# Masked attention, two graph attention layers and an edge network, batched

A Trainium2 kernel in Tile, and a series of changes to it. Each change is traced through the code, then its result is given.

Each batch item passes through three generators: `first` (masked multi-head attention and a second attention layer), `second` (two `gat` calls and the edge-network operands) and `third` (the output layer), while `edges` runs the pairwise Gelu messages. `body` calls `together`, which advances `edges` one step per trip and interleaves `third` of the previous item, `second` of the next and `first` of the one after, in that order, at rates set by their yield counts. TensorE writes matmuls and transposes into PSUM, with three `pt` slots shared by `first`, `second` and `third` and separate pools for `up` and `agg`. ScalarE and VectorE empty PSUM into SBUF tiles, most of whose tags have one slot, and GpSimd does masks, products and bf16 splits. Tile supplies the semaphores, and a tile gets its slot at its first write, in code order within its tag.

## The inputs

The reference program's inputs, by name, type and shape:

~~~text
x: float32 [64, 256, 128]
adj: float32 [64, 256, 256]
L0_gnn_Wq: float32 [128, 128]
L0_gnn_bq: float32 [128]
L0_gnn_Wk: float32 [128, 128]
L0_gnn_bk: float32 [128]
L0_gnn_Wv: float32 [128, 128]
L0_gnn_bv: float32 [128]
L0_gnn_Wo: float32 [128, 128]
L0_gnn_bo: float32 [128]
L1_gnn_W_pre: float32 [128, 128]
L1_gnn_a_snd: float32 [128]
L1_gnn_a_rec: float32 [128]
L2_gnn_W0: float32 [128, 128]
L2_gnn_a_src0: float32 [4, 32]
L2_gnn_a_dst0: float32 [4, 32]
L2_gnn_W1: float32 [128, 128]
L2_gnn_a_src1: float32 [4, 32]
L2_gnn_a_dst1: float32 [4, 32]
L3_gnn_W1: float32 [256, 128]
L3_gnn_b1: float32 [128]
L3_gnn_g1: float32 [128]
L3_gnn_be1: float32 [128]
L3_gnn_W2: float32 [256, 128]
L3_gnn_b2: float32 [128]
L3_gnn_g2: float32 [128]
L3_gnn_be2: float32 [128]
~~~

## The kernel

This version passes the check below.

~~~python
from contextlib import ExitStack
import concourse.bass as bass
import concourse.tile as tile
from concourse import mybir
from concourse.masks import make_identity
from concourse._compat import with_exitstack
F32 = mybir.dt.float32
BF16 = mybir.dt.bfloat16
AF = mybir.ActivationFunctionType
ALU = mybir.AluOpType
AX = mybir.AxisListType
P = 128
D = 128
N = 256
NB = N // P
HEADS = 8
HD = D // HEADS
RG, HG = 4, HEADS // 4
K = 4
KD = D // K
I8, J16, JG = 8, 16, 16
HALF, R, GQ = 2, 4, 4
HRG = HALF * R * GQ
SEGS = HALF * R
ROW_I = 3 * J16
ROW_S = ROW_I + 3 * I8
ROWS = ROW_S + 9 * GQ
PAD = 24
LAG = 4
EPS = 1e-5
SLOPE = 0.2
BIG = 1e30
@with_exitstack
def gnn_stack_kernel(
    ctx: ExitStack,
    tc: tile.TileContext,
    x, adj, Wq, bq, Wk, bk, Wv, bv, Wo, bo, W_pre, a_snd, a_rec,
    W0, a_src0, a_dst0, W1, a_src1, a_dst1,
    L3W1, L3b1, L3g1, L3be1, L3W2, L3b2, L3g2, L3be2,
    out,
):
    nc = tc.nc
    V, S, G, T = nc.vector, nc.scalar, nc.gpsimd, nc.tensor
    NBATCH = x.shape[0]
    const = ctx.enter_context(tc.tile_pool(name="const", bufs=1))
    big = ctx.enter_context(tc.tile_pool(name="big", bufs=2))
    work = ctx.enter_context(tc.tile_pool(name="work", bufs=1))
    small = ctx.enter_context(tc.tile_pool(name="small", bufs=2))
    edge = ctx.enter_context(tc.tile_pool(name="edge", bufs=2))
    dram = ctx.enter_context(tc.tile_pool(name="dram", bufs=1, space=bass.MemoryType.DRAM))
    psum_u = ctx.enter_context(tc.tile_pool(name="psum_u", bufs=2, space=bass.MemoryType.PSUM))
    psum = ctx.enter_context(tc.tile_pool(name="psum", bufs=3, space=bass.MemoryType.PSUM))
    psum_a = ctx.enter_context(tc.tile_pool(name="psum_a", bufs=1, space=bass.MemoryType.PSUM))
    def ct(shape, name):
        return const.tile(shape, F32, tag=name, name=name)
    def pt():
        return psum.tile([P, 512], F32, tag="pt", name="pt")
    def load(src, name):
        t = ct(list(src.shape), name)
        nc.sync.dma_start(t, src)
        return t
    def load_row(src, name):
        t = ct([P, D], name)
        nc.sync.dma_start(t, src[None, :].to_broadcast([P, D]))
        return t
    def load_col(src, name):
        t = ct([P, 1], name)
        nc.sync.dma_start(t, src[:, None])
        return t
    ident = ct([P, P], "ident")
    make_identity(nc, ident)
    ident_b = const.tile([P, P], BF16, tag="ident_b", name="ident_b")
    V.tensor_copy(ident_b, ident)
    ones = ct([P, N], "ones")
    V.memset(ones, 1.0)
    m_half = ct([P, NB], "m_half")
    V.memset(m_half, -0.5)
    eps_c = ct([P, 1], "eps")
    V.memset(eps_c, EPS)
    def load_t(src, name):
        raw = work.tile([P, P], F32, tag="wraw", name="wraw", bufs=2)
        nc.sync.dma_start(raw, src)
        p = pt()
        T.transpose(p[:, :P], raw, ident)
        t = ct([P, P], name) if name else work.tile([P, P], F32, tag="wraw", name="wraw_t", bufs=2)
        V.tensor_copy(t, p[:, :P])
        return t
    def by_heads(src, bias, first, name):
        p = load_t(src, None)
        t = ct([P, HG, RG * 32], name)
        V.memset(t, 0.0)
        V.tensor_copy(t.rearrange("p a (r c) -> p (a r) c", c=32)[:, :, 1:1 + HD],
                      p.rearrange("p (h d) -> p h d", d=HD))
        c = ct([P, HG], name + "_b")
        V.memset(c, 0.0)
        for h in range(HEADS):
            a, r = divmod(h, RG)
            V.memset(c[32 * r:32 * r + 1, a:a + 1], first)
            nc.sync.dma_start(c[32 * r + 1:32 * r + 1 + HD, a:a + 1], bias[h * HD:(h + 1) * HD][:, None])
        return t, c
    wq_p, bq_p = by_heads(Wq, bq, 0.0, "wq")
    wk_p, bk_p = by_heads(Wk, bk, -1.0, "wk")
    wv_t, wo_t = load_t(Wv, "wv"), load_t(Wo, "wo")
    va = ct([P, NB, HEADS, 32], "va")
    V.memset(va, 0.0)
    V.memset(va[:, :, :, 0:1], 1.0)
    tiny = ct([P, 32], "tiny")
    V.memset(tiny, 0.0)
    V.memset(tiny[:, 0:1], 1e-8)
    mx_p = ct([P, NB, HG, RG, 32], "mx_p")
    V.memset(mx_p, 0.0)
    bv_r, bo_r = load_row(bv, "bv"), load_row(bo, "bo")
    wpre = load(W_pre, "wpre")
    arec = load_col(a_rec, "arec")
    asnd_c = load_col(a_snd, "asnd_c")
    asnd = ct([P, P], "asnd")
    V.tensor_copy(asnd, asnd_c.to_broadcast([P, P]))
    head_rows = ct([P, HEADS], "head_rows")
    V.memset(head_rows, 1.0)
    G.affine_select(out=head_rows, in_=head_rows, compare_op=ALU.is_ge, fill=0.0,
                    base=0, pattern=[[-HD, HEADS]], channel_multiplier=1)
    G.affine_select(out=head_rows, in_=head_rows, compare_op=ALU.is_ge, fill=0.0,
                    base=HD - 1, pattern=[[HD, HEADS]], channel_multiplier=-1)
    eye = work.tile([P, NB, N], F32, tag="mask", name="eye")
    V.memset(eye, 0.0)
    for nb in range(NB):
        V.tensor_copy(eye[:, nb, nb * P:(nb + 1) * P], ident)
    neg_eye = ct([P, NB, N], "neg_eye")
    V.tensor_scalar(neg_eye, eye, -1.0, None, op0=ALU.mult)
    low_eye = ct([P, NB, N], "low_eye")
    V.tensor_scalar(low_eye, eye, -3e38, None, op0=ALU.mult)
    def load_heads(a, name):
        t = ct([P, K], name)
        V.memset(t, 0.0)
        for k in range(K):
            nc.sync.dma_start(t[k * KD:(k + 1) * KD, k:k + 1], a[k, :][:, None])
        return t
    def gat_weights(W, a_src, a_dst, n):
        dst = load_heads(a_dst, f"dst{n}")
        dst_b = ct([P, K, P], f"dstb{n}")
        V.tensor_copy(dst_b, dst[:, :, None].to_broadcast([P, K, P]))
        return load(W, f"w{n}"), load_heads(a_src, f"src{n}"), dst_b
    gat0 = gat_weights(W0, a_src0, a_dst0, 0)
    gat1 = gat_weights(W1, a_src1, a_dst1, 1)
    w1a, w1b = load(L3W1[0:D, :], "w1a"), load(L3W1[D:2 * D, :], "w1b")
    w2a, w2b = load(L3W2[0:D, :], "w2a"), load(L3W2[D:2 * D, :], "w2b")
    b1_r, g1_r, be1_r = load_row(L3b1, "b1"), load_row(L3g1, "g1"), load_row(L3be1, "be1")
    b2_r, g2_r, be2_r = load_row(L3b2, "b2"), load_row(L3g2, "g2"), load_row(L3be2, "be2")
    def rows(r):
        return r[:, None, :].to_broadcast([P, NB, D])
    def stats(t):
        st = small.tile([P, NB, 6], F32, tag="st", name="st")
        mv = small.tile([P, NB, 2], F32, tag="mv", name="mv", bufs=4)
        for nb in range(NB):
            V.bn_stats(st[:, nb, :], t[:, nb, :])
            V.bn_aggr(mv[:, nb, :], st[:, nb, :])
        return mv
    def normalised(t, o):
        mv = stats(t)
        yield
        rs = small.tile([P, NB], F32, tag="rs", name="rs")
        V.tensor_scalar(rs, mv[:, :, 1], EPS, None, op0=ALU.add)
        G.tensor_tensor(rs, rs, m_half, op=ALU.pow)
        yield
        yield
        for nb in range(NB):
            V.tensor_scalar(o[:, nb, :], t[:, nb, :], mv[:, nb, 0:1], rs[:, nb:nb + 1],
                            op0=ALU.subtract, op1=ALU.mult)
        yield
    def transposed(t, o, func=AF.Copy):
        p = pt()
        for nb in range(NB):
            T.transpose(p[:, nb * P:(nb + 1) * P], t[:, nb, :], ident)
        yield
        S.activation(o, p[:, :N], func)
        yield
    def ln_relu_t(t, o=None):
        xn = work.tile([P, NB, D], F32, tag="xn", name="xn")
        yield from normalised(t, xn)
        if o is None:
            o = work.tile([P, N], F32, tag="hT", name="hT")
        yield from transposed(xn, o, AF.Relu)
        return o
    def mm(o, lhsT, rhs, start=True, stop=True):
        return T.matmul(o, lhsT=lhsT, rhs=rhs, start=start, stop=stop)
    def tokens(hT, w):
        p = pt().rearrange("p (a d) -> p a d", a=4)[:, :NB, :]
        for nb in range(NB):
            mm(p[:, nb, :], hT[:, nb * P:(nb + 1) * P], w)
        return p
    def shifted_exp(e):
        mx = small.tile([P, 8], F32, tag="mx", name="mx")
        V.tensor_reduce(mx, e, axis=AX.X, op=ALU.max)
        yield
        V.tensor_tensor(e, e, mx[:, :, None].to_broadcast([P, 8, N]), op=ALU.subtract)
        yield
        S.activation(e, e, AF.Exp)
        yield
    def rows_to_columns(e):
        eT = big.tile([P, NB, 8, P], F32, tag="eT", name="eT", bufs=1)
        for mb in range(NB):
            for h in range(0, 8, 4):
                p = pt()
                for j in range(4):
                    T.transpose(p[:, j * P:(j + 1) * P], e[:, h + j, mb * P:(mb + 1) * P], ident)
                yield
                S.activation(eT[:, mb, h:h + 4, :].rearrange("p a b -> p (a b)"), p, AF.Copy)
                yield
        return eT
    def weighted_sums(eT, values, width):
        pc = pt()[:, :8 * width].rearrange("p (h d) -> p h d", h=8)
        for h in range(8):
            for mb in range(NB):
                mm(pc[:, h, :], eT[:, mb, h, :], values(h, mb), start=mb == 0, stop=mb == NB - 1)
            if h % 2:
                yield
        return pc
    def mha(hT, ad, adT, xt):
        p = pt().rearrange("p (a n) -> p a n", a=HG)
        pk = pt().rearrange("p (a n) -> p a n", a=HG)
        for a in range(HG):
            mm(p[:, a], wq_p[:, a], hT)
            mm(pk[:, a], wk_p[:, a], hT)
        pv = tokens(hT, wv_t)
        mask, maskT = (work.tile([P, NB, N], BF16, tag=t, name=t) for t in ("mask0", "maskT0"))
        G.tensor_scalar(mask, ad, 0.0, -BIG, op0=ALU.is_equal, op1=ALU.mult)
        G.tensor_scalar(maskT, adT, 0.0, -BIG, op0=ALU.is_equal, op1=ALU.mult)
        yield
        qT = work.tile([P, HG, N], F32, tag="lo", name="qT")
        kT = work.tile([P, HG, N], F32, tag="mask", name="kT")
        for a in range(HG):
            V.tensor_scalar(qT[:, a], p[:, a], bq_p[:, a:a + 1], HD ** -0.5, op0=ALU.add, op1=ALU.mult)
            S.activation(kT[:, a], pk[:, a], AF.Identity, bias=bk_p[:, a:a + 1])
        for nb in range(NB):
            V.tensor_tensor(va[:, nb, :, 1:1 + HD], pv[:, nb, :].rearrange("p (h d) -> p h d", h=HEADS),
                            bv_r.rearrange("p (h d) -> p h d", h=HEADS), op=ALU.add)
        yield
        def scores(m, left, right, nb, r):
            p = pt().rearrange("p (a n) -> p a n", a=HG)
            rows_r = slice(32 * r, 32 * (r + 1))
            mm(p, ident_b, m[:, nb:nb + 1, :].to_broadcast([P, HG, N]), stop=False)
            for a in range(HG):
                mm(p[:, a], left[rows_r, a, nb * P:(nb + 1) * P], right[rows_r, a, :], start=False, stop=a == HG - 1)
            return p
        for nb in range(NB):
            for r in range(RG):
                ps = scores(mask, qT, kT, nb, r)
                yield
                V.tensor_reduce(mx_p[:, nb, :, r, 0], ps, axis=AX.X, op=ALU.max)
                yield
        pm = pt().rearrange("p (a n) -> p a n", a=HG)
        for nb in range(NB):
            for a in range(HG):
                T.transpose(pm[:, a, nb * P:(nb + 1) * P], mx_p[:, nb, a].rearrange("p r c -> p (r c)"), ident)
        yield
        V.tensor_tensor(qT, qT, pm, op=ALU.add)
        yield
        cn = work.tile([P, HG, N], F32, tag="mk", name="cn")
        for nb in range(NB):
            e, em = (big.tile([P, RG, HG, N], F32, tag=t, name=t, bufs=1) for t in ("e", "em"))
            for r in range(RG):
                S.activation(e[:, r], scores(maskT, kT, qT, nb, r), AF.Exp)
            yield
            for r in range(RG):
                G.tensor_tensor(em[:, r], e[:, r], adT[:, nb:nb + 1, :].to_broadcast([P, HG, N]), op=ALU.mult)
            yield
            pc = pt().rearrange("p (a n) -> p a n", a=HG)
            for a in range(HG):
                for r in range(RG):
                    mm(pc[32 * r:32 * (r + 1), a, :], tiny, e[:, r, a, :], stop=False)
                for r in range(RG):
                    mm(pc[32 * r:32 * (r + 1), a, :], va[:, nb, a * RG + r, :], em[:, r, a, :],
                       start=False)
                yield
            if nb == 0:
                S.activation(cn, pc, AF.Copy)
            else:
                V.tensor_tensor(cn, cn, pc, op=ALU.add)
            yield
        pn = pt().rearrange("p (b h c) -> p b h c", b=NB, h=HEADS)
        for nb in range(NB):
            for a in range(HG):
                T.transpose(pn[:, nb, a * RG:(a + 1) * RG].rearrange("p h c -> p (h c)"),
                            cn[:, a, nb * P:(nb + 1) * P], ident)
        yield
        z = small.tile([P, NB, HEADS], F32, tag="z", name="z")
        V.reciprocal(z, pn[:, :, :, 0])
        cx = work.tile([P, NB, D], F32, tag="gs", name="cx")
        for nb in range(NB):
            V.tensor_tensor(cx[:, nb].rearrange("p (h d) -> p h d", h=HEADS), pn[:, nb, :, 1:1 + HD],
                            z[:, nb, :, None].to_broadcast([P, HEADS, HD]), op=ALU.mult)
        yield
        cT = work.tile([P, N], F32, tag="cT", name="cT")
        yield from transposed(cx, cT)
        po = tokens(cT, wo_t)
        V.tensor_tensor(xt, xt, rows(bo_r), op=ALU.add)
        yield
        V.tensor_tensor(xt, xt, po, op=ALU.add)
        yield
    def attention(hT, adT, xt):
        gT = work.tile([P, N], F32, tag="gT", name="gT")
        p = pt()
        mm(p[:, :N], wpre, hT)
        mk = work.tile([P, NB, N], F32, tag="mk", name="mk")
        V.tensor_tensor(mk, adT, neg_eye, op=ALU.is_gt)
        off = work.tile([P, NB, N], F32, tag="mask", name="off")
        V.tensor_scalar(off, mk, 1.0, BIG, op0=ALU.subtract, op1=ALU.mult)
        yield
        S.activation(gT, p[:, :N], AF.Copy)
        yield
        pe = pt()
        mm(pe[:, :N], asnd, gT)
        for nb in range(NB):
            mm(pe[:, N + nb:N + nb + 1], gT[:, nb * P:(nb + 1) * P], arec)
        yield
        er = small.tile([P, NB], F32, tag="er", name="er")
        V.tensor_copy(er, pe[:, N:N + NB])
        lo = work.tile([P, NB, N], F32, tag="lo", name="lo")
        for nb in range(NB):
            V.tensor_scalar(lo[:, nb, :], pe[:, :N], er[:, nb:nb + 1], None, op0=ALU.add)
        yield
        V.scalar_tensor_tensor(lo, lo, SLOPE, lo, op0=ALU.mult, op1=ALU.max)
        V.tensor_tensor(lo, lo, off, op=ALU.add)
        yield
        mx = small.tile([P, NB], F32, tag="mx1", name="mx1")
        z = small.tile([P, NB], F32, tag="z1", name="z1")
        V.tensor_reduce(mx, lo, axis=AX.X, op=ALU.max)
        V.tensor_tensor(lo, lo, mx[:, :, None].to_broadcast([P, NB, N]), op=ALU.subtract)
        yield
        S.activation(lo, lo, AF.Exp)
        ph = tokens(hT, wpre)
        yield
        V.tensor_reduce(z, lo, axis=AX.X, op=ALU.add)
        V.reciprocal(z, z)
        V.tensor_tensor(lo, lo, mk, op=ALU.mult)
        gs = work.tile([P, NB, D], F32, tag="gs", name="gs")
        V.tensor_tensor(gs, ph, z[:, :, None].to_broadcast([P, NB, D]), op=ALU.mult)
        yield
        po = pt().rearrange("p (a d) -> p a d", a=4)[:, :NB, :]
        for sb in range(NB):
            for rb in range(NB):
                mm(po[:, sb, :], lo[:, rb, sb * P:(sb + 1) * P], gs[:, rb, :], start=rb == 0, stop=rb == NB - 1)
        yield
        V.tensor_tensor(xt, xt, po, op=ALU.add)
        yield
    def gat(hT, off, weights):
        W, src, dst_b = weights
        wT = work.tile([P, N], F32, tag="wT", name="wT")
        p = pt()
        mm(p[:, :N], W, hT)
        pw = tokens(hT, W)
        yield
        S.activation(wT, p[:, :N], AF.Copy)
        wa = work.tile([P, NB, K, KD + 1], F32, tag="wa", name="wa")
        V.memset(wa[:, :, :, KD:KD + 1], 1.0)
        for nb in range(NB):
            V.tensor_copy(wa[:, nb, :, :KD], pw[:, nb, :].rearrange("p (k d) -> p k d", k=K))
        yield
        pq = pt()
        for nb in range(NB):
            mm(pq[:, nb * K:(nb + 1) * K], wT[:, nb * P:(nb + 1) * P], src)
        yield
        sc = small.tile([P, NB * K], F32, tag="sc", name="sc")
        V.tensor_copy(sc, pq[:, :NB * K])
        e = big.tile([P, 8, N], F32, tag="eg", name="eg", bufs=1)
        for k in range(0, K, 2):
            ps = pt().rearrange("p (a b) -> p a b", a=2)
            for j in range(2):
                mm(ps[:, j, :], dst_b[:, k + j, :], wT)
            yield
            for nb in range(NB):
                V.tensor_tensor(e[:, nb * K + k:nb * K + k + 2, :], ps,
                                sc[:, nb * K + k:nb * K + k + 2, None].to_broadcast([P, 2, N]), op=ALU.add)
            yield
        V.scalar_tensor_tensor(e, e, SLOPE, e, op0=ALU.mult, op1=ALU.max)
        yield
        for nb in range(NB):
            V.tensor_tensor(e[:, nb * K:(nb + 1) * K, :], e[:, nb * K:(nb + 1) * K, :],
                            off[:, nb:nb + 1, :].to_broadcast([P, K, N]), op=ALU.add)
            yield
        yield from shifted_exp(e)
        eT = yield from rows_to_columns(e)
        pc = yield from weighted_sums(eT, lambda h, jb: wa[:, jb, h % K, :], KD + 1)
        z = small.tile([P, 8], F32, tag="z", name="zg")
        V.reciprocal(z, pc[:, :, KD])
        o = work.tile([P, NB, D], F32, tag="o", name="o")
        V.tensor_tensor(o.rearrange("p b (k d) -> p (b k) d", k=K), pc[:, :, :KD],
                        z[:, :, None].to_broadcast([P, 8, KD]), op=ALU.mult)
        ex = work.tile([P, NB, D], F32, tag="ex", name="ex")
        V.tensor_scalar(ex, o, 0.0, None, op0=ALU.min)
        yield
        S.activation(ex, ex, AF.Exp)
        yield
        V.tensor_scalar(ex, ex, 1.0, None, op0=ALU.subtract)
        V.scalar_tensor_tensor(o, o, 0.0, ex, op0=ALU.max, op1=ALU.add)
        yield
        return o
    def pair(shape, name, pool=const, dtype=F32):
        return [pool.tile(shape, dtype, tag=f"{name}{u}", name=f"{name}{u}") for u in range(2)]
    x1_, x2_, ad_, adT_ = (pair([P, NB, D], "x1"), pair([P, NB, D], "x2"),
                           pair([P, NB, N], "ad"), pair([P, NB, N], "adT"))
    hT3_, ag_ = pair([P, N], "hT3"), pair([P, HALF, D], "ag")
    adP_, rs_ = pair([P, HRG, JG], "adP"), pair([P, HRG, JG], "rsP")
    aj_d, bi_d = pair([3, N, D], "aj_d", dram, BF16), pair([3, N, D], "bi_d", dram, BF16)
    sd_d, var_d = pair([3, HRG * JG, P], "sd_d", dram, BF16), pair([N, N], "var_d", dram)
    mov_ = pair([P, JG, GQ, D], "mov", dtype=BF16)
    stat_ = pair([P, JG, P], "stat", dtype=BF16)
    rows16b = const.tile([J16, P], BF16, tag="rows16b", name="rows16b")
    V.tensor_copy(rows16b.rearrange("j (i k) -> j i k", i=I8), ident_b[0:J16, None, 0:J16].to_broadcast([J16, I8, J16]))
    rows8 = work.tile([I8, P], F32, tag="wraw", name="rows8", bufs=2)
    V.memset(rows8, 1.0)
    G.affine_select(out=rows8, in_=rows8, compare_op=ALU.is_ge, fill=0.0,
                    base=0, pattern=[[1, P]], channel_multiplier=-J16)
    G.affine_select(out=rows8, in_=rows8, compare_op=ALU.is_ge, fill=0.0,
                    base=J16 - 1, pattern=[[-1, P]], channel_multiplier=J16)
    rows8b = const.tile([I8, P], BF16, tag="rows8b", name="rows8b")
    V.tensor_copy(rows8b, rows8)
    def split3(src, parts, rest, eng):
        eng.tensor_copy(parts[0], src)
        eng.tensor_tensor(rest, src, parts[0], op=ALU.subtract)
        eng.tensor_copy(parts[1], rest)
        eng.tensor_tensor(rest, rest, parts[1], op=ALU.subtract)
        eng.tensor_copy(parts[2], rest)
    be3 = const.tile([P, 3, D], BF16, tag="be3", name="be3")
    be_rest = work.tile([P, D], F32, tag="wraw", name="be_rest", bufs=2)
    split3(be1_r, [be3[:, t, :] for t in range(3)], be_rest, V)
    be_d = dram.tile([3, D], BF16, tag="be_d", name="be_d")
    nc.sync.dma_start(be_d[None], be3[0:1])
    for mov, stat in zip(mov_, stat_):
        V.memset(mov, 0.0)
        for s in range(3):
            nc.sync.dma_start(stat[s * J16:(s + 1) * J16], rows16b[:, None, :].to_broadcast([J16, JG, P]))
            nc.sync.dma_start(stat[ROW_I + s * I8:ROW_I + (s + 1) * I8], rows8b[:, None, :].to_broadcast([I8, JG, P]))
            for g in range(GQ):
                row = ROW_S + (s * GQ + g) * 3
                nc.sync.dma_start(mov[row:row + 3, :, g, :], be_d[:, None, :].to_broadcast([3, JG, D]))
    wd_ = pair([P, PAD + GQ * JG * 32], "wd")
    for t in wd_:
        G.memset(t, 0.0)
    def by_pairs(dst, src):
        for k in range(I8):
            nc.sync.dma_start(dst[k * J16:(k + 1) * J16],
                              src[k * HRG:(k + 1) * HRG, :].rearrange("h (j g) -> j h g", g=JG))
    def first(b, u):
        xt, ad, adT = x1_[u], ad_[u], adT_[u]
        nc.sync.dma_start(xt, x[b].rearrange("(a p) d -> p a d", p=P))
        nc.sync.dma_start(ad, adj[b].rearrange("(a p) m -> p a m", p=P))
        yield
        p = pt()
        for nb in range(NB):
            for mb in range(NB):
                T.transpose(p[:, mb * N + nb * P:mb * N + (nb + 1) * P], ad[:, nb, mb * P:(mb + 1) * P], ident)
        S.activation(adT.rearrange("p a n -> p (a n)"), p, AF.Copy)
        hT = yield from ln_relu_t(xt)
        yield from mha(hT, ad, adT, xt)
        hT = yield from ln_relu_t(xt)
        yield from attention(hT, adT, xt)
    def second(b, u):
        xt, ad, x2, hT3, rs = x1_[u], ad_[u], x2_[u], hT3_[u], rs_[u]
        by_pairs(adP_[u], adj[b])
        off = work.tile([P, NB, N], F32, tag="off", name="off2")
        V.tensor_tensor(off, ad, low_eye, op=ALU.is_gt)
        V.tensor_scalar(off, off, 1.0, BIG, op0=ALU.subtract, op1=ALU.mult)
        yield
        hT = yield from ln_relu_t(xt, work.tile([P, N], F32, tag="hT2", name="hT2"))
        g1 = yield from gat(hT, off, gat0)
        g1T = work.tile([P, N], F32, tag="hT2", name="g1T")
        yield from transposed(g1, g1T)
        g2 = yield from gat(g1T, off, gat1)
        V.tensor_tensor(x2, xt, g2, op=ALU.add)
        yield from ln_relu_t(x2, hT3)
        cen = []
        for w, bias in ((w1a, None), (w1b, b1_r)):
            pm = tokens(hT3, w)
            yield
            m = work.tile([P, NB, D], F32, tag="m", name="m", bufs=2)
            if bias is None:
                V.tensor_copy(m, pm)
            else:
                V.tensor_tensor(m, pm, rows(bias), op=ALU.add)
            mv = stats(m)
            for nb in range(NB):
                V.tensor_scalar(m[:, nb, :], m[:, nb, :], mv[:, nb, 0:1], None, op0=ALU.subtract)
            cen.append(m)
            yield
        cj, ci = cen
        rest = work.tile([P, NB, D], F32, tag="xn", name="rest")
        for c, dst in ((cj, aj_d[u]), (ci, bi_d[u])):
            sc = work.tile([P, NB, D], F32, tag="scl", name="scl")
            V.tensor_tensor(sc, c, rows(g1_r), op=ALU.mult)
            parts = work.tile([P, 3, NB, D], BF16, tag="parts", name="parts", bufs=2)
            split3(sc, [parts[:, s] for s in range(3)], rest, G)
            for s in range(3):
                nc.sync.dma_start(dst[s].rearrange("(a p) d -> p a d", p=P), parts[:, s])
            yield
        cjT = work.tile([P, N], F32, tag="cjT", name="cjT")
        ciT = work.tile([P, N], F32, tag="ciT", name="ciT")
        yield from transposed(cj, cjT)
        yield from transposed(ci, ciT)
        sj = work.tile([P, N], F32, tag="sj", name="sj")
        si = work.tile([P, N], F32, tag="si", name="si")
        S.activation(sj, cjT, AF.Square)
        S.activation(si, ciT, AF.Square)
        V.tensor_scalar(ciT, ciT, 2.0, None, op0=ALU.mult)
        yield
        pg = pt().rearrange("p (a n) -> p a n", a=NB)
        for ib in range(NB):
            cols = slice(ib * P, (ib + 1) * P)
            mm(pg[:, ib, :], ones[:, :P], sj, stop=False)
            mm(pg[:, ib, :], si[:, cols], ones, start=False, stop=False)
            mm(pg[:, ib, :], ciT[:, cols], cjT, start=False)
        yield
        vr = work.tile([P, NB, N], F32, tag="vr", name="vr")
        V.tensor_scalar(vr, pg, 1.0 / D, 0.0, op0=ALU.mult, op1=ALU.max)
        nc.sync.dma_start(var_d[u].rearrange("(a p) n -> p a n", p=P), vr)
        vp = work.tile([P, HRG, JG], F32, tag="vp", name="vp")
        by_pairs(vp, var_d[u])
        yield
        vpf, rsf = vp.rearrange("p a b -> p (a b)"), rs.rearrange("p a b -> p (a b)")
        S.activation(vpf, vpf, AF.Sqrt, bias=eps_c)
        V.reciprocal(rsf, vpf)
        sd3 = work.tile([P, 3, HRG * JG], BF16, tag="sd3", name="sd3")
        sd_rest = work.tile([P, HRG * JG], F32, tag="off", name="sd_rest")
        split3(vpf, [sd3[:, s] for s in range(3)], sd_rest, G)
        yield
        sdT = work.tile([P, 3, HRG * JG], BF16, tag="sdT", name="sdT")
        for s in range(3):
            p = psum.tile([P, 512], BF16, tag="pt", name="ptb")
            for k in range(4):
                T.transpose(p[:, k * P:(k + 1) * P], sd3[:, s, k * P:(k + 1) * P], ident_b)
            yield
            S.activation(sdT[:, s, :], p, AF.Copy)
            nc.sync.dma_start(sd_d[u][s].rearrange("(k q) p -> q k p", q=P),
                              sdT[:, s, :].rearrange("q (k p) -> q k p", k=4))
            yield
    def load_segment(u, hr):
        mov, stat = mov_[hr % 2], stat_[hr % 2]
        for s in range(3):
            if hr < 2:
                nc.sync.dma_start(mov[s * J16:(s + 1) * J16],
                                  aj_d[u][s].rearrange("(j k) d -> j k d", k=JG)[:, :, None, :]
                                  .to_broadcast([J16, JG, GQ, D]))
            row = ROW_I + s * I8
            nc.sync.dma_start(mov[row:row + I8].rearrange("i k g d -> i k (g d)"),
                              bi_d[u][s].rearrange("(i h) d -> i (h d)", i=I8)
                              [:, None, hr * GQ * D:(hr + 1) * GQ * D].to_broadcast([I8, JG, GQ * D]))
            row = ROW_S + s * GQ * 3
            src = sd_d[u][s].rearrange("(a g k) p -> a g (k p)", g=GQ, k=JG)[hr]
            nc.sync.dma_start(stat[row:row + GQ * 3].rearrange("r k p -> r (k p)"),
                              src[:, None, :].to_broadcast([GQ, 3, JG * P]))
    def edges(b, u, last=False):
        rs, adP = rs_[u], adP_[u]
        agg = psum_a.tile([P, HALF, D], F32, tag="agg", name="agg")
        steps = SEGS * JG // 2
        msgs = {}
        def columns(hr):
            G.tensor_tensor(wd_[hr % 2][:, PAD:].rearrange("p (n c) -> p n c", c=32)[:, :, :I8],
                            adP[:, hr * GQ:(hr + 1) * GQ, :].rearrange("p g k -> p (g k)")[:, :, None]
                            .to_broadcast([P, GQ * JG, I8]),
                            head_rows[:, None, :].to_broadcast([P, GQ * JG, I8]), op=ALU.mult)
        def arguments(t):
            hr, k = divmod(t, JG // 2)
            up = psum_u.tile([P, 2, GQ, D], F32, tag="up", name="up")
            for q in range(2):
                mm(up[:, q], stat_[hr % 2][0:ROWS, 2 * k + q, :], mov_[hr % 2][0:ROWS, 2 * k + q])
            if t % 2 == 0:
                msgs[t // 2] = edge.tile([P, 2, 2, GQ, D], F32, tag="ms", name="ms", bufs=3)
            ms = msgs[t // 2]
            scale = rs[:, hr * GQ:(hr + 1) * GQ, 2 * k:2 * k + 2].rearrange("p g q -> p q g")
            V.tensor_tensor(ms[:, t % 2], up, scale[:, :, :, None].to_broadcast([P, 2, GQ, D]), op=ALU.mult)
            if t % 2:
                S.activation(ms.rearrange("p a b c d -> p (a b c d)"), ms.rearrange("p a b c d -> p (a b c d)"), AF.Gelu)
        def reduce(t):
            hr, k = divmod(t, JG // 2)
            half, r = divmod(hr, R)
            for q in range(2):
                for g in range(GQ):
                    c = PAD + (g * JG + 2 * k + q) * 32 - I8 * r
                    mm(agg[g * 32:(g + 1) * 32, half, :], wd_[hr % 2][:, c:c + 32], msgs[t // 2][:, t % 2, q, g, :],
                       start=r == 0 and k == 0 and q == 0, stop=r == R - 1 and k == JG // 2 - 1 and q == 1)
        columns(0)
        load_segment(u, 1)
        yield
        for t in range(steps + LAG):
            if t < steps:
                nxt = t // (JG // 2) + 1
                if t % (JG // 2) == JG // 4 and nxt < SEGS:
                    columns(nxt)
                if t % (JG // 2) == 0 and 2 <= nxt < SEGS:
                    load_segment(u, nxt)
                if t == (SEGS - 1) * (JG // 2) and not last:
                    load_segment(1 - u, 0)
                arguments(t)
            if t >= LAG:
                reduce(t - LAG)
            yield
        S.activation(ag_[u], agg, AF.Copy)
        yield
    def third(b, u):
        xt, hT3, ag = x2_[u], hT3_[u], ag_[u]
        yield
        aT = work.tile([P, N], F32, tag="aT", name="aT")
        p = pt()
        for h in range(HALF):
            T.transpose(p[:, h * P:(h + 1) * P], ag[:, h, :], ident)
        yield
        for h in range(HALF):
            S.activation(aT.rearrange("p (i h r g) -> p h g r i", i=I8, h=HALF, r=R)[:, h],
                         p[:, h * P:(h + 1) * P].rearrange("p (g r i) -> p g r i", g=GQ, r=R), AF.Copy)
        yield
        pu = pt().rearrange("p (a d) -> p a d", a=4)[:, :NB, :]
        for nb in range(NB):
            ns = slice(nb * P, (nb + 1) * P)
            mm(pu[:, nb, :], hT3[:, ns], w2a, stop=False)
            mm(pu[:, nb, :], aT[:, ns], w2b, start=False)
        yield
        uu = work.tile([P, NB, D], F32, tag="uu", name="uu")
        V.tensor_tensor(uu, pu, rows(b2_r), op=ALU.add)
        un = work.tile([P, NB, D], F32, tag="un", name="un")
        yield from normalised(uu, un)
        V.tensor_tensor(un, un, rows(g2_r), op=ALU.mult)
        V.tensor_tensor(un, un, rows(be2_r), op=ALU.add)
        V.tensor_tensor(un, un, xt, op=ALU.add)
        nc.sync.dma_start(out[b].rearrange("(a p) d -> p a d", p=P), un)
    def run(steps):
        n = 0
        for _ in steps:
            n += 1
        return n
    def together(main, n_main, others):
        done = [0] * len(others)
        for i in range(n_main):
            next(main, None)
            for k, (gen, n, lo, hi) in enumerate(others):
                while i >= lo and done[k] * (hi - lo) < (i + 1 - lo) * n and done[k] <= n:
                    next(gen, None)
                    done[k] += 1
        run(main)
        for gen, *_ in others:
            run(gen)
    assert NBATCH % 2 == 0 and NBATCH >= 6
    n_steps = SEGS * JG // 2 + LAG
    n_first = run(first(0, 0))
    gen = second(0, 0)
    n_second = run(gen)
    run(first(1, 1))
    load_segment(0, 0)
    def body(b, u, before=True, one=True, two=True):
        others = []
        if before:
            others.append((third(b - 1, 1 - u), 8, 2, 14))
        if one:
            others.append((second(b + 1, 1 - u), n_second, 0, (SEGS - 2) * JG // 2))
        if two:
            others.append((first(b + 2, u), n_first, 0, SEGS * JG // 2))
        together(edges(b, u, last=not one), n_steps, others)
    body(0, 0, before=False)
    body(1, 1)
    with tc.For_i(2, NBATCH - 2, 2) as i:
        for u in range(2):
            body(i + u, u)
    body(NBATCH - 2, 0, two=False)
    body(NBATCH - 1, 1, one=False, two=False)
    run(third(NBATCH - 1, 1))
_INS = ['x', 'adj', 'L0_gnn_Wq', 'L0_gnn_bq', 'L0_gnn_Wk', 'L0_gnn_bk', 'L0_gnn_Wv', 'L0_gnn_bv',
        'L0_gnn_Wo', 'L0_gnn_bo', 'L1_gnn_W_pre', 'L1_gnn_a_snd', 'L1_gnn_a_rec',
        'L2_gnn_W0', 'L2_gnn_a_src0', 'L2_gnn_a_dst0', 'L2_gnn_W1', 'L2_gnn_a_src1', 'L2_gnn_a_dst1',
        'L3_gnn_W1', 'L3_gnn_b1', 'L3_gnn_g1', 'L3_gnn_be1', 'L3_gnn_W2', 'L3_gnn_b2', 'L3_gnn_g2',
        'L3_gnn_be2']
def kernel(**inputs):
    import numpy as _np
    import concourse.bacc as _bacc
    import concourse.tile as _tile
    from concourse import mybir as _mybir
    from concourse.bass_utils import run_bass_kernel_spmd as _run
    nc = _bacc.Bacc("TRN2", target_bir_lowering=False, num_devices=1)
    arrays, args = {}, []
    for name in _INS:
        a = _np.ascontiguousarray(inputs[name])
        arrays[f"in_{name}_dram"] = a
        args.append(nc.dram_tensor(f"in_{name}_dram", a.shape, _mybir.dt.from_np(a.dtype), kind="ExternalInput").ap())
    shape = tuple(inputs["x"].shape)
    args.append(nc.dram_tensor("out_0_dram", shape, _mybir.dt.float32, kind="ExternalOutput").ap())
    with _tile.TileContext(nc) as tc:
        gnn_stack_kernel(tc, *args)
    r = _run(nc, [arrays], core_ids=[0])
    return r.results[0]["out_0_dram"]
~~~

## The check

Each version is built for the chip and then run in the instruction-level simulator with its race detector on. The run must end, and the outputs must be finite and agree with the reference within bounds. A version can fail by a data race (a PSUM bank conflict among them), a semaphore race, a deadlock, NaN or inf, wrong values, a read of memory that it has not written, or a refusal by the build. The simulator fills memory that was never written with NaN and refuses most reads of bytes that still belong to an earlier tile. Tile gives a tile its slot at its first write; tiles of one tag take their slots in the order in which the code first writes them, while other ready work may be reordered; a deadlock over slots is found when the kernel is built.

## Change 1, to the kernel above

~~~diff
--- before.py
+++ after.py
@@ -226,8 +226,8 @@
         G.tensor_scalar(mask, ad, 0.0, -BIG, op0=ALU.is_equal, op1=ALU.mult)
         G.tensor_scalar(maskT, adT, 0.0, -BIG, op0=ALU.is_equal, op1=ALU.mult)
         yield
-        qT = work.tile([P, HG, N], F32, tag="lo", name="qT")
-        kT = work.tile([P, HG, N], F32, tag="mask", name="kT")
+        qT = work.tile([P, HG, N], F32, tag="qT", name="qT")
+        kT = work.tile([P, HG, N], F32, tag="kT", name="kT")
         for a in range(HG):
             V.tensor_scalar(qT[:, a], p[:, a], bq_p[:, a:a + 1], HD ** -0.5, op0=ALU.add, op1=ALU.mult)
             S.activation(kT[:, a], pk[:, a], AF.Identity, bias=bk_p[:, a:a + 1])
@@ -240,7 +240,7 @@
             rows_r = slice(32 * r, 32 * (r + 1))
             mm(p, ident_b, m[:, nb:nb + 1, :].to_broadcast([P, HG, N]), stop=False)
             for a in range(HG):
-                mm(p[:, a], left[rows_r, a, nb * P:(nb + 1) * P], right[rows_r, a, :], start=False, stop=a == HG - 1)
+                mm(p[:, a], left[rows_r, a, nb * P:(nb + 1) * P], right[rows_r, a, :], start=False)
             return p
         for nb in range(NB):
             for r in range(RG):
@@ -255,15 +255,16 @@
         yield
         V.tensor_tensor(qT, qT, pm, op=ALU.add)
         yield
-        cn = work.tile([P, HG, N], F32, tag="mk", name="cn")
-        for nb in range(NB):
-            e, em = (big.tile([P, RG, HG, N], F32, tag=t, name=t, bufs=1) for t in ("e", "em"))
+        cn = work.tile([P, HG, N], F32, tag="cn", name="cn")
+        for nb in range(NB):
+            e, em = (big.tile([P, RG, HG, N], F32, tag=t, name=t, bufs=1) for t in ("e", "eT"))
             for r in range(RG):
-                S.activation(e[:, r], scores(maskT, kT, qT, nb, r), AF.Exp)
-            yield
-            for r in range(RG):
+                ps = scores(maskT, kT, qT, nb, r)
+                yield
+                S.activation(e[:, r], ps, AF.Exp)
+                yield
                 G.tensor_tensor(em[:, r], e[:, r], adT[:, nb:nb + 1, :].to_broadcast([P, HG, N]), op=ALU.mult)
-            yield
+                yield
             pc = pt().rearrange("p (a n) -> p a n", a=HG)
             for a in range(HG):
                 for r in range(RG):
@@ -285,7 +286,7 @@
         yield
         z = small.tile([P, NB, HEADS], F32, tag="z", name="z")
         V.reciprocal(z, pn[:, :, :, 0])
-        cx = work.tile([P, NB, D], F32, tag="gs", name="cx")
+        cx = work.tile([P, NB, D], F32, tag="cx", name="cx")
         for nb in range(NB):
             V.tensor_tensor(cx[:, nb].rearrange("p (h d) -> p h d", h=HEADS), pn[:, nb, :, 1:1 + HD],
                             z[:, nb, :, None].to_broadcast([P, HEADS, HD]), op=ALU.mult)
~~~

The change gives `qT`, `kT`, `cn` and `cx` their own tags, moves `em` to the tag `eT`, splits the exp and mask steps with a yield after each, and drops the `stop` argument in `scores`. Two things are to be checked: whether `em` and the `eT` of `rows_to_columns` can each release their one slot while sharing `pt`, and whether `p[:, 1]` still accumulates onto its mask term.

In `body(0, 0, before=False)` each trip runs `second` (91 yields over 48 trips) before `first` (79 over 64). `em` of `nb == 0` is first written in step 30 of `first`, at `i` = 23, and last read by the `va` matmuls of step 41, at `i` = 32. The second `gat` enters `rows_to_columns` at step 51 of `second`, `i` = 26, so its `eT` queues for the one slot behind a live `em`.

Three of its `p` tiles are transposed at `i` = 26, 27 and 28. Each is emptied only by the `S.activation` that writes `eT`, so `pt` stands at 3 of 3. The fourth `p` is next in tag order at `i` = 29; the `r == 3` scores and then `pc` come after it. `em` needs both of those before it is released, and the circle is closed.

In `scores` the mask matmul starts all 512 columns of one bank, so on the chip both `a` slices add. `stop` marks `last_mm`, which the Trainium skill's PSUM page says has no observable effect on hardware. The slots alone stop the build.

Verdict: it deadlocks.

Result: the version deadlocked.

~~~text
DeadlockException: Deadlock detected!
Tile wa_2762 (needed by I-2763, InstMemset from kernel.py::356) is waiting for a slot of tag 'wa' (without tag= or offset=, a tile's tag is its name) of pool 'work' (bufs=1); all of that tag's slots are held by wa_1650.
Tile eT_1783 (needed by I-1789, InstActivation from kernel.py::207) is waiting for a slot of tag 'eT' (without tag= or offset=, a tile's tag is its name) of pool 'big' (bufs=1); all of that tag's slots are held by eT_1687.
Tile pt_1848 (needed by I-1849, InstMatmult from kernel.py::205) is waiting for a slot of tag 'pt' (without tag= or offset=, a tile's tag is its name) of pool 'psum' (bufs=3); all of that tag's slots are held by pt_1784, pt_1807, pt_1827.
If the tiles on a line above must be live at the same time, raise bufs= for their tag or give some of them another tag.
[cut]
~~~

## Change 2, to the kernel above

~~~diff
--- before.py
+++ after.py
@@ -240,7 +240,7 @@
             rows_r = slice(32 * r, 32 * (r + 1))
             mm(p, ident_b, m[:, nb:nb + 1, :].to_broadcast([P, HG, N]), stop=False)
             for a in range(HG):
-                mm(p[:, a], left[rows_r, a, nb * P:(nb + 1) * P], right[rows_r, a, :], start=False, stop=a == HG - 1)
+                mm(p[:, a], left[rows_r, a, nb * P:(nb + 1) * P], right[rows_r, a, :], start=False)
             return p
         for nb in range(NB):
             for r in range(RG):
@@ -255,28 +255,26 @@
         yield
         V.tensor_tensor(qT, qT, pm, op=ALU.add)
         yield
-        cn = work.tile([P, HG, N], F32, tag="mk", name="cn")
-        for nb in range(NB):
-            e, em = (big.tile([P, RG, HG, N], F32, tag=t, name=t, bufs=1) for t in ("e", "em"))
+        pc = pt().rearrange("p (a n) -> p a n", a=HG)
+        for nb in range(NB):
+            e, em = (big.tile([P, RG, HG, N], F32, tag=t, name=t, bufs=1) for t in ("e", "eT"))
             for r in range(RG):
-                S.activation(e[:, r], scores(maskT, kT, qT, nb, r), AF.Exp)
-            yield
-            for r in range(RG):
+                ps = scores(maskT, kT, qT, nb, r)
+                yield
+                S.activation(e[:, r], ps, AF.Exp)
+                yield
                 G.tensor_tensor(em[:, r], e[:, r], adT[:, nb:nb + 1, :].to_broadcast([P, HG, N]), op=ALU.mult)
-            yield
-            pc = pt().rearrange("p (a n) -> p a n", a=HG)
+                yield
             for a in range(HG):
                 for r in range(RG):
-                    mm(pc[32 * r:32 * (r + 1), a, :], tiny, e[:, r, a, :], stop=False)
+                    mm(pc[32 * r:32 * (r + 1), a, :], tiny, e[:, r, a, :], start=nb == 0, stop=False)
                 for r in range(RG):
                     mm(pc[32 * r:32 * (r + 1), a, :], va[:, nb, a * RG + r, :], em[:, r, a, :],
-                       start=False)
-                yield
-            if nb == 0:
-                S.activation(cn, pc, AF.Copy)
-            else:
-                V.tensor_tensor(cn, cn, pc, op=ALU.add)
-            yield
+                       start=False, stop=nb == NB - 1)
+                yield
+        cn = work.tile([P, HG, N], F32, tag="cn", name="cn")
+        S.activation(cn, pc, AF.Copy)
+        yield
         pn = pt().rearrange("p (b h c) -> p b h c", b=NB, h=HEADS)
         for nb in range(NB):
             for a in range(HG):
@@ -285,7 +283,7 @@
         yield
         z = small.tile([P, NB, HEADS], F32, tag="z", name="z")
         V.reciprocal(z, pn[:, :, :, 0])
-        cx = work.tile([P, NB, D], F32, tag="gs", name="cx")
+        cx = work.tile([P, NB, D], F32, tag="cx", name="cx")
         for nb in range(NB):
             V.tensor_tensor(cx[:, nb].rearrange("p (h d) -> p h d", h=HEADS), pn[:, nb, :, 1:1 + HD],
                             z[:, nb, :, None].to_broadcast([P, HEADS, HD]), op=ALU.mult)
~~~

The change accumulates both `nb` passes in one `pc`, copies it once to `cn`, retags `cn`, `cx` and `em`, drops the `stop` argument in `scores`, and adds yields per `r`. Two things are to be checked: whether `em` and the `eT` of `rows_to_columns` can alternate in one slot while `pc` holds a `pt` slot, and whether each half of `pc` keeps its `nb == 0` sum when `nb == 1` adds.

`pc` is first written by the `tiny` matmuls in step 40 of `first`, so until then it holds no `pt` slot. In `body(0, 0, before=False)`, `second` spreads 91 yields over 48 trips and `first` 78 over 64. `em` of `nb == 0` is written from step 30 (`i` = 23) and read until step 41 (`i` = 32). The second `gat` enters `rows_to_columns` at step 51 (`i` = 26).

Its first three `p` tiles are transposed at `i` = 26, 27 and 28. Their copies write `eT`, whose one slot `em` has, so `pt` is at 3 of 3. The fourth `p` waits at `i` = 29; the `r == 3` scores and `pc` follow it in tag order; `em` is released only after both.

Both halves of `pc` share a 2 KiB bank. At `nb == 0` each `a == 1` start clears the written bits of `a == 0` in its quadrant (Trainium skill, PSUM page), so `nb == 1` overwrites that half. That second fault shows only in a run; the slot circle is met first, at build.

Verdict: it deadlocks.

Result: the version deadlocked.

~~~text
DeadlockException: Deadlock detected!
Tile off_2474 (needed by I-2475, InstTensorScalarPtr from kernel.py::305) is waiting for a slot of tag 'mask' of pool 'work' (bufs=1); all of that tag's slots are held by kT_1334.
Tile wa_2756 (needed by I-2757, InstMemset from kernel.py::353) is waiting for a slot of tag 'wa' (without tag= or offset=, a tile's tag is its name) of pool 'work' (bufs=1); all of that tag's slots are held by wa_1646.
Tile eT_1778 (needed by I-1784, InstActivation from kernel.py::207) is waiting for a slot of tag 'eT' (without tag= or offset=, a tile's tag is its name) of pool 'big' (bufs=1); all of that tag's slots are held by eT_1701.
[cut]
~~~

## Change 3, to the kernel above

~~~diff
--- before.py
+++ after.py
@@ -121,6 +121,9 @@
                     base=0, pattern=[[-HD, HEADS]], channel_multiplier=1)
     G.affine_select(out=head_rows, in_=head_rows, compare_op=ALU.is_ge, fill=0.0,
                     base=HD - 1, pattern=[[HD, HEADS]], channel_multiplier=-1)
+    parity = ct([P, 2], "parity")
+    for j in range(2):
+        V.tensor_reduce(parity[:, j:j + 1], head_rows[:, j::2], axis=AX.X, op=ALU.add)
     eye = work.tile([P, NB, N], F32, tag="mask", name="eye")
     V.memset(eye, 0.0)
     for nb in range(NB):
@@ -259,11 +262,12 @@
         for nb in range(NB):
             e, em = (big.tile([P, RG, HG, N], F32, tag=t, name=t, bufs=1) for t in ("e", "em"))
             for r in range(RG):
-                S.activation(e[:, r], scores(maskT, kT, qT, nb, r), AF.Exp)
-            yield
-            for r in range(RG):
+                ps = scores(maskT, kT, qT, nb, r)
+                yield
+                S.activation(e[:, r], ps, AF.Exp)
+                yield
                 G.tensor_tensor(em[:, r], e[:, r], adT[:, nb:nb + 1, :].to_broadcast([P, HG, N]), op=ALU.mult)
-            yield
+                yield
             pc = pt().rearrange("p (a n) -> p a n", a=HG)
             for a in range(HG):
                 for r in range(RG):
~~~

The change adds a constant tile `parity` reduced from alternate columns of `head_rows`, and in `mha` runs score, exp and multiply for each `r` in turn with a yield after each. Two things are to be checked: whether the `parity` reductions read only finished columns of `head_rows` and disturb no other tile, and whether every `ps` obtains and releases a `pt` slot across the new yields.

`head_rows` has 8 columns, all filled by `V.memset(head_rows, 1.0)` and then rewritten by two `G.affine_select` calls; Tile's tracked dependencies order the reductions after them. `head_rows[:, j::2]` takes columns 0, 2, 4, 6 and then 1, 3, 5, 7. `parity` is alone on its `const` tag and adds one 32-byte slot; the printed tiles then come to 207.5 KiB of the 208 KiB usable, so it fits and touches no other tile.

Each `ps` is written in one step and read in the next by `S.activation(e[:, r], ps, AF.Exp)`. For `nb == 1`, `e` waits for the `pc` matmuls of `nb == 0`, whose `pt` tile comes earlier in tag order. `em` has its own tag, so the `eT` that `second` writes between these steps waits only for an earlier `eT`, read by `weighted_sums` matmuls into an earlier `pt` tile.

A `ps` or a transposed `p` in one of the 3 slots is therefore emptied without any `pt` tile written later. Each drains, and the next in order takes its slot. `xn`, the one `work` tag that both `first` and `second` write, does not cross either: with 79 and 91 yields `second` first writes it at `i` = 2, 35 and 39 and `first` at `i` = 3 and 53, and each use ends by the next trip.

Verdict: it passes the check.

Result: the version passed the check.

## Change 4, on top of change 3

~~~diff
--- before.py
+++ after.py
@@ -121,9 +121,6 @@
                     base=0, pattern=[[-HD, HEADS]], channel_multiplier=1)
     G.affine_select(out=head_rows, in_=head_rows, compare_op=ALU.is_ge, fill=0.0,
                     base=HD - 1, pattern=[[HD, HEADS]], channel_multiplier=-1)
-    parity = ct([P, 2], "parity")
-    for j in range(2):
-        V.tensor_reduce(parity[:, j:j + 1], head_rows[:, j::2], axis=AX.X, op=ALU.add)
     eye = work.tile([P, NB, N], F32, tag="mask", name="eye")
     V.memset(eye, 0.0)
     for nb in range(NB):
@@ -229,8 +226,8 @@
         G.tensor_scalar(mask, ad, 0.0, -BIG, op0=ALU.is_equal, op1=ALU.mult)
         G.tensor_scalar(maskT, adT, 0.0, -BIG, op0=ALU.is_equal, op1=ALU.mult)
         yield
-        qT = work.tile([P, HG, N], F32, tag="lo", name="qT")
-        kT = work.tile([P, HG, N], F32, tag="mask", name="kT")
+        qT = work.tile([P, HG, N], F32, tag="qT", name="qT")
+        kT = work.tile([P, HG, N], F32, tag="kT", name="kT")
         for a in range(HG):
             V.tensor_scalar(qT[:, a], p[:, a], bq_p[:, a:a + 1], HD ** -0.5, op0=ALU.add, op1=ALU.mult)
             S.activation(kT[:, a], pk[:, a], AF.Identity, bias=bk_p[:, a:a + 1])
@@ -243,7 +240,7 @@
             rows_r = slice(32 * r, 32 * (r + 1))
             mm(p, ident_b, m[:, nb:nb + 1, :].to_broadcast([P, HG, N]), stop=False)
             for a in range(HG):
-                mm(p[:, a], left[rows_r, a, nb * P:(nb + 1) * P], right[rows_r, a, :], start=False, stop=a == HG - 1)
+                mm(p[:, a], left[rows_r, a, nb * P:(nb + 1) * P], right[rows_r, a, :], start=False)
             return p
         for nb in range(NB):
             for r in range(RG):
@@ -258,9 +255,9 @@
         yield
         V.tensor_tensor(qT, qT, pm, op=ALU.add)
         yield
-        cn = work.tile([P, HG, N], F32, tag="mk", name="cn")
-        for nb in range(NB):
-            e, em = (big.tile([P, RG, HG, N], F32, tag=t, name=t, bufs=1) for t in ("e", "em"))
+        pc = pt().rearrange("p (a n) -> p a n", a=HG)
+        for nb in range(NB):
+            e, em = (big.tile([P, RG, HG, N], F32, tag=t, name=t, bufs=1) for t in ("e", "eT"))
             for r in range(RG):
                 ps = scores(maskT, kT, qT, nb, r)
                 yield
@@ -268,19 +265,16 @@
                 yield
                 G.tensor_tensor(em[:, r], e[:, r], adT[:, nb:nb + 1, :].to_broadcast([P, HG, N]), op=ALU.mult)
                 yield
-            pc = pt().rearrange("p (a n) -> p a n", a=HG)
             for a in range(HG):
                 for r in range(RG):
-                    mm(pc[32 * r:32 * (r + 1), a, :], tiny, e[:, r, a, :], stop=False)
+                    mm(pc[32 * r:32 * (r + 1), a, :], tiny, e[:, r, a, :], start=nb == 0, stop=False)
                 for r in range(RG):
                     mm(pc[32 * r:32 * (r + 1), a, :], va[:, nb, a * RG + r, :], em[:, r, a, :],
-                       start=False)
-                yield
-            if nb == 0:
-                S.activation(cn, pc, AF.Copy)
-            else:
-                V.tensor_tensor(cn, cn, pc, op=ALU.add)
-            yield
+                       start=False, stop=nb == NB - 1)
+                yield
+        cn = work.tile([P, HG, N], F32, tag="cn", name="cn")
+        S.activation(cn, pc, AF.Copy)
+        yield
         pn = pt().rearrange("p (b h c) -> p b h c", b=NB, h=HEADS)
         for nb in range(NB):
             for a in range(HG):
@@ -289,7 +283,7 @@
         yield
         z = small.tile([P, NB, HEADS], F32, tag="z", name="z")
         V.reciprocal(z, pn[:, :, :, 0])
-        cx = work.tile([P, NB, D], F32, tag="gs", name="cx")
+        cx = work.tile([P, NB, D], F32, tag="cx", name="cx")
         for nb in range(NB):
             V.tensor_tensor(cx[:, nb].rearrange("p (h d) -> p h d", h=HEADS), pn[:, nb, :, 1:1 + HD],
                             z[:, nb, :, None].to_broadcast([P, HEADS, HD]), op=ALU.mult)
~~~

The change removes `parity`, retags `qT`, `kT`, `cn`, `cx` and `em`, drops the `stop` argument in `scores`, and accumulates both `nb` passes in one `pc`. Two things are to be checked: whether the `start` matmuls for one `a` leave the other `a`'s sum in `pc` able to accumulate at `nb == 1`, and whether `em` and `rows_to_columns`' `eT` can share one slot while `pc` occupies `pt`.

`pc[:, 0]` and `pc[:, 1]` are 256 fp32 columns each of one 2 KiB bank. At `nb == 0` the `tiny` matmuls of `a == 1` carry `start`, which clears the bank's written bits over quadrant `r`, the finished `a == 0` columns included (Trainium skill, PSUM page). At `nb == 1` the `tiny` matmuls of `a == 0` come with `start=False`, find clear bits and overwrite, so that half loses its `nb == 0` sum. This fault needs a run to appear; the slots are settled before, at build.

`em` and the `eT` of `rows_to_columns` now share one slot, unlike in the version it starts from. `first` yields 78 times over 64 trips and `second` 91 over 48. `em` of `nb == 0` is live from `i` = 23 to `i` = 32; the second `gat` transposes `p` tiles at `i` = 26, 27 and 28.

Those three fill `pt`, each waiting for a copy into `eT`, which waits for `em`. `em` waits for the `r == 3` scores and `pc`, as yet unwritten, both queued in `pt` behind the fourth `p`. The circle has no free slot.

Verdict: it deadlocks.

Result: the version deadlocked.

~~~text
DeadlockException: Deadlock detected!
Tile wa_2756 (needed by I-2757, InstMemset from kernel.py::353) is waiting for a slot of tag 'wa' (without tag= or offset=, a tile's tag is its name) of pool 'work' (bufs=1); all of that tag's slots are held by wa_1646.
Tile eT_1778 (needed by I-1784, InstActivation from kernel.py::207) is waiting for a slot of tag 'eT' (without tag= or offset=, a tile's tag is its name) of pool 'big' (bufs=1); all of that tag's slots are held by eT_1701.
Tile pt_1844 (needed by I-1845, InstMatmult from kernel.py::205) is waiting for a slot of tag 'pt' (without tag= or offset=, a tile's tag is its name) of pool 'psum' (bufs=3); all of that tag's slots are held by pt_1779, pt_1799, pt_1823.
If the tiles on a line above must be live at the same time, raise bufs= for their tag or give some of them another tag.
[cut]
~~~
